# A change to a kernel

A Trainium2 kernel in raw Bass. Each change is traced through the code before it is run; then its result is given, and at the end why.

## The inputs

From the reference program:

~~~python
kernel_name = 'mk_lm_tower_d1_tok_ids1024_r4_ac8eb6'
~~~

The reference program's inputs, by name, type and shape:

~~~text
x: int32 [2, 2048]
L0_tok_emb: float32 [8000, 256]
L0_tok_wq: float32 [256, 256]
L0_tok_bq: float32 [256]
L0_tok_wk: float32 [256, 256]
L0_tok_bk: float32 [256]
L0_tok_wv: float32 [256, 256]
L0_tok_bv: float32 [256]
L0_tok_wo: float32 [256, 256]
L0_tok_bo: float32 [256]
L0_attn_f_in_w: float32 [1024, 256]
L0_attn_f_conv_w: float32 [512, 4]
L0_attn_f_conv_b: float32 [512]
L0_attn_f_xproj_w: float32 [48, 512]
L0_attn_f_dt_w: float32 [512, 16]
L0_attn_f_dt_b: float32 [512]
L0_attn_f_A_log: float32 [512, 16]
L0_attn_f_D: float32 [512]
L0_attn_f_out_w: float32 [256, 512]
L0_attn_b_in_w: float32 [1024, 256]
L0_attn_b_conv_w: float32 [512, 4]
L0_attn_b_conv_b: float32 [512]
L0_attn_b_xproj_w: float32 [48, 512]
L0_attn_b_dt_w: float32 [512, 16]
L0_attn_b_dt_b: float32 [512]
L0_attn_b_A_log: float32 [512, 16]
L0_attn_b_D: float32 [512]
L0_attn_b_out_w: float32 [256, 512]
L0_ffn_U1: float32 [256, 64]
L0_ffn_V1: float32 [64, 1024]
L0_ffn_b1: float32 [1024]
L0_ffn_U2: float32 [1024, 64]
L0_ffn_V2: float32 [64, 256]
L0_ffn_b2: float32 [256]
~~~

## The kernel

This version passes the check below. Parts that the changes do not touch are left out, as marked.

~~~python
# ... lines 1 to 5 stand in the diff
F32R = mybir.dt.float32r
I32 = mybir.dt.int32
U32 = mybir.dt.uint32
ALU = mybir.AluOpType
ACT = mybir.ActivationFunctionType
AX = mybir.AxisListType
P = 128
B, S, D = 2, 2048, 256
T = B * S
VOCAB = 8000
H, DK = 16, 16
HG = 4
G = B * H // HG
HP = HG // 2
PARTS = 2
WEIGHT_STEPS = [(0, 0, 0), (0, 0, 1), (1, 0, 0), (1, 0, 1), (0, 1, 0), (0, 1, 1)]
Q_PART = [0, 0, 1]
K_PART = [0, 1, 0]
KQ = DK * len(Q_PART)
KQM = KQ + PARTS
CH = 512
NC = S // CH
NT = S // P
KD = D // P
VW = 32
LN_EPS = 1e-5
DI, DS, DC, R = 512, 16, 4, 16
ND = DI // P
X_DT, X_B, X_C, X_DT2 = 0, 32, 64, 96
XPW = X_DT2 + R + 1
FF, RK = 1024, 64
ONE = 1
@contextmanager
def semaphores(nc):
    taken = []
    def sem(name, start=ONE):
        taken.append(nc.alloc_semaphore(name=name))
        if start:
            nc.sync.sem_inc(taken[-1], start)
        return taken[-1]
    yield sem
    nc.clear_and_free_semaphores(taken)
    nc.all_engine_barrier()
def identity(pool, tile, cleared, done):
    pool.memset(tile, 0.0).then_inc(cleared, 1)
# ... lines 51 to 57 stand in the diff
        def pb(name, shape, dt):
            return ctx.enter_context(nc.psum_tensor(name, shape, dt))
        ident = sb("p_ident", [P, P], FP32)
        w_sb = [sb(f"p_w{n}", [P, KD, D], FP32) for n in "qkv"]
        b_col = [sb(f"p_b{n}", [P, KD], FP32) for n in "qk"]
# ... lines 63 to 65 left out
        ids_f = sb("p_ids_f", [NI, 4, P], FP32)
        ids_t = sb("p_ids_t", [P, NI], U32)
        ids_c = sb("p_ids_c", [P, 2, 4], U32)
        rows = sb("p_rows", [P, 2, 4, D], FP32)
        w_parts = [sb(f"p_wp{n}", [P, PARTS, KD, D], F32R) for n in "qkv"]
# ... lines 71 to 77 stand in the diff
        cleared, ident_ok = sem("p_cleared"), sem("p_ident_ok")
        ids_step, ids_col, ids_ok = sem("ids_step"), sem("ids_col"), sem("ids_ok")
        ids_copied = sem("ids_copied")
        rows_in = [sem("rows_in0", 0), sem("rows_in1", 0)]
        ht_ps, ht_high, ht_ok = sem("ht_ps"), sem("ht_high"), sem("ht_ok")
        w_high, w_low = sem("w_high"), sem("w_low")
        mm_done = [sem("q_mm"), sem("k_mm")]
# ... lines 85 to 96 stand in the diff
                sp.dma_start(ids_i[:, :], x.rearrange("b (n p) -> (b n) p", p=P)).then_inc(ids_in, 16)
                for w, src in zip(w_sb, weights):
                    sp.dma_start(w[:, :, :], src.rearrange("(k p) n -> p k n", p=P)).then_inc(w_in, 16)
                for bc, src in zip(b_col, biases):
# ... lines 101 to 115 stand in the diff
                pool.wait_ge(ids_ok, ONE + 1)
                for n in range(B * NC):
                    buf = n % 2
                    if n >= 2:
                        pool.wait_ge(ht_ps, ONE + n - 1)
                    nc.gpsimd.tensor_copy(ids_c[:, buf], ids_t[:, n * 4:n * 4 + 4]).then_inc(ids_copied, 1)
                    pool.wait_ge(ids_copied, ONE + n + 1)
                    for t in range(4):
                        nc.gpsimd.indirect_dma_start(
                            rows[:, buf, t], None, emb,
                            bass.IndirectOffsetOnAxis(ids_c[:, buf, t:t + 1], 0)).then_inc(rows_in[buf], 16)
            @block.tensor
            def _(pe):
# ... lines 129 to 131 left out
                def turned(n):
                    buf = n % 2
                    pe.wait_ge(rows_in[buf], n // 2 * 64 + 64)
                    pe.wait_ge(ht_ok, ONE + n)
                    for t in range(4):
                        for k in range(KD):
                            last = nc.tensor.transpose(ps_t[:, k, t * P:(t + 1) * P],
                                                       rows[:, buf, t, k * P:(k + 1) * P], ident[:, :])
                    last.then_inc(ht_ps, 1)
                def products(out, stationary, moving, steps):
# ... lines 142 to 166 stand in the diff
                    act.wait_ge(ht_ps, ONE + n + 1)
                    nc.scalar.activation(hT[:, n % 2, 0], ps_t[:, :, :], ACT.Copy).then_inc(ht_high, 1)
                act.wait_ge(w_in, ONE + 96)
                for w in range(3):
                    nc.scalar.activation(w_parts[w][:, 0], w_sb[w][:, :, :], ACT.Copy).then_inc(w_high, 1)
                turned_high(0)
                for n in range(B * NC):
                    buf = n % 2
                    for a in range(2):
# ... lines 176 to 187 stand in the diff
                nc.vector.tensor_scalar(ids_f[:, 1], ids_f[:, 0], 0.0, float(VOCAB), ALU.is_lt, ALU.mult).then_inc(ids_step, 1)
                dve.wait_ge(ids_step, ONE + 2)
                nc.vector.tensor_tensor(ids_f[:, 2], ids_f[:, 0], ids_f[:, 1], ALU.add).then_inc(ids_step, 1)
                dve.wait_ge(ids_step, ONE + 3)
                nc.vector.tensor_scalar(ids_f[:, 3], ids_f[:, 2], float(VOCAB - 1), 0.0, ALU.min, ALU.max).then_inc(ids_step, 1)
                dve.wait_ge(ids_col, ONE + 1)
                nc.vector.tensor_copy(ids_t[:, :], ps_t[:, 0, 0:NI]).then_inc(ids_ok, 1)
                def turned_low(n):
                    dve.wait_ge(ht_high, ONE + n + 1)
                    nc.vector.tensor_tensor(hT[:, n % 2, 1], ps_t[:, :, :], hT[:, n % 2, 0].bitcast(FP32), ALU.subtract).then_inc(ht_ok, 1)
                dve.wait_ge(w_in, ONE + 96)
                for w in range(3):
# ... lines 200 to 216 stand in the diff
                        last = nc.vector.tensor_tensor(
                            v_all[:, b, g, c * 4:(c + 1) * 4],
# ... lines 219 to 240 stand in the diff
        ps_m = pb("a_ps_m", [P, MR, CH], FP32)
        ps_o = pb("a_ps_o", [P, CH], FP32)
# ... lines 243 to 259 stand in the diff
        ITEMS = HG * NT
# ... lines 261 to 267 stand in the diff
            return ps_s[:, slot(i) % SR]
        def maxed(r, b):
            return 2 * r + b // 2 + 1
        ps_n = ps_s[0:NM, NEG % SR, 0:P]
        def groups(eng, body):
            with eng.Fori(0, (G - 2) // 2) as i:
                for buf in range(2):
                    body(i * 2 + buf, buf, False)
            body(G - 2, 0, False)
            body(G - 1, 1, True)
        def groups_first(eng, body, hinted=False):
            body(0, 0, True, False)
            with nc.Fori(0, (G - 2) // 2, engines=[eng.engine], hint_back_edge=hinted) as i:
                body(i * 2 + 1, 1, False, False)
                body(i * 2 + 2, 0, False, False)
            body(G - 1, 1, False, True)
# ... lines 284 to 302 stand in the diff
                        for i in range(PARTS):
                            row = r * (P // 2) + KQ + i
                            dst = q_st[row:row + 1, buf, bass.ds(c, 1)].bitcast(FP32).rearrange("a c h (s n) -> a (c h s) n", n=P)
# ... lines 306 to 319 stand in the diff
                        sp.dma_start(o_scr[bass.ds(g, 1), h, :, bass.ds(c * CH, CH)].rearrange("g r s -> (g r) s"),
                                     o_sb[h * VW:h * VW + DK + 1, :]).then_inc(o_stored, 16)
                def body(g, buf, last):
                    with sp.Fori(1, NC) as c:
# ... lines 324 to 328 left out
                    if not last:
                        if not (isinstance(g, int) and g == G - 2):
                            sp.wait_ge(scored, ONE + (g + 1) * NC * ITEMS)
                            load(g + 2, buf)
                groups(sp, body)
                sp.wait_ge(o_stored, ONE + 16 * HG * G * NC)
            @block.gpsimd
            def _(pool):
                nc.gpsimd.memset(v_st[:, :, :, :, :], 0.0).then_inc(consts, 1)
                pool.wait_ge(consts, ONE + 1)
                nc.gpsimd.memset(v_st[:, :, :, :, DK:DK + 1], 1.0).then_inc(consts, 1)
# ... lines 340 to 342 left out
                for i, first in enumerate((P // 4, 3 * P // 4)):
                    nc.gpsimd.memset(k_st[first:first + P // 4, 1].bitcast(FP32), 1.0).then_inc(ones_ok, 1)
                    pool.wait_ge(ones_ok, ONE + i + 1)
                def stage_v(g, buf):
                    pool.nop(nofuse=True)
                    nc.gpsimd.tensor_copy(
                        v_st[:, buf, :, :, 0:DK],
                        v_all.rearrange("p b g t (h d) -> p (b g) t h d", d=DK)[:, bass.ds(g, 1)]
                        .rearrange("p g t h d -> p (g t) h d")).then_inc(v_staged, 1)
                def low(m):
                    pool.wait_ge(neg_h, ONE + m + 1)
                    pool.nop(nofuse=True)
                    nc.gpsimd.tensor_tensor(neg_rows[:, 1], neg_col[:, :], neg_rows[:, 0].bitcast(FP32), ALU.subtract).then_inc(neg_t, 1)
                stage_v(0, 0)
                low(0)
# ... lines 358 to 366 left out
            def _(pe):
                def max_free(m, i):
                    r, b = divmod(i, MR)
                    if r or not isinstance(m, int) or m:
                        pe.wait_ge(m_maxed, ONE + m * OPS + maxed(r - 1, b))
                def max_score(buf, c, i):
                    pair, st, tc, half = i // 32, i // 8 % 4, i // 2 % 4, i % 2
                    row = half * (P // 2)
                    nc.tensor.matmul(ps_m[:, i % MR], q_st[row:row + KQ, buf, c, pair, st * P:(st + 1) * P],
                                     k_st[row:row + KQ, buf, pair, tc * CH:(tc + 1) * CH],
                                     start=True, stop=True).then_inc(m_scored, 1)
                def max_blocks(m, buf, c, first, end, loads):
                    for i in range(first, end):
                        if i % 32 < 2 and loads is not None:
                            pe.wait_ge(loaded[buf][2 * (i // 32) + i % 2], ONE + loads)
                        max_free(m, i)
                        max_score(buf, c, i)
                def transpose_neg(m):
                    pe.wait_ge(neg_ok, ONE + m + 1)
                    nc.tensor.transpose(ps_n, neg[:, :], ident32[:, :]).then_inc(neg_ps, 1)
# ... lines 387 to 395 left out
                def turned_score(buf, c, t, h):
                    row = h % 2 * (P // 2)
                    nc.tensor.matmul(turned(HG * t + HEADS.index(h)), k_st[row:row + KQM, buf, h // 2, t * P:(t + 1) * P],
                                     q_st[row:row + KQM, buf, c, h // 2], start=True, stop=True).then_inc(scored, 1)
                def values(buf, t, half):
                    cols = slice(half * CH // 2, (half + 1) * CH // 2)
                    for h in range(HG):
                        last = nc.tensor.matmul(ps_o[h * VW:(h + 1) * VW, cols], v_st[:, buf, t, h],
                                                probs[:, t % PR, h, cols], start=t == 0 and half == 0, stop=t == NT - 1 and half == 1)
                    if half:
                        last.then_inc(pv_done, 1)
                def chunk(g, buf, c, v_buf, first, second, with_neg):
                    e = g * NC + c
                    pe.wait_ge(neg_in, ONE + 32 * PARTS * (e + 1))
                    loads = 16 * len(Q_PART) * (g + (3 if buf else 2))
                    for t in range(NT):
                        block, ahead = (first, 1) if t + EARLY < NT else (second, 2)
                        for j in range(HG):
                            i = HG * t + j
                            m = (i + HG * EARLY) % BLK
# ... lines 416 to 418 left out
                            if block is not None:
                                m_buf, m_c = block
                                if m_buf != buf and m_c == 0 and m % 32 < 2:
                                    pe.wait_ge(loaded[m_buf][2 * (m // 32) + m % 2], ONE + loads)
# ... lines 423 to 425 left out
                            if block is not None:
                                max_score(m_buf, m_c, m)
                            if j % 2 and (t >= LAG or v_buf is not None):
                                if j == 1:
                                    pe.wait_ge(exped, ONE + e * ITEMS + HG * (t - LAG + 1))
                                if j == 1 and t == LAG:
                                    pe.wait_ge(o_copied, ONE + e)
# ... lines 433 to 443 stand in the diff
                    following = [(buf, c) for c in range(NC)] + ([None] * 2 if last else [(1 - buf, 0), (1 - buf, 1)])
                    for c in range(NC):
                        chunk(g, buf, c, buf if c else None if first else 1 - buf, following[c + 1], following[c + 2],
                              following[c + 1] is not None)
                groups_first(pe, body, hinted=True)
                pe.wait_ge(exped, ONE + G * NC * ITEMS)
                for t in range(NT - LAG, NT):
                    for half in range(2):
                        values(1, t, half)
            @block.scalar
            def _(act):
                def copy_neg(m):
                    act.wait_ge(neg_ps, ONE + m + 1)
                    act.wait_ge(neg_in, ONE + 32 * PARTS * m)
                    nc.scalar.activation(neg_col[:, :], ps_n, ACT.Copy)
                    nc.scalar.activation(neg_rows[:, 0], ps_n, ACT.Copy).then_inc(neg_h, 1)
                def copy_out(e):
                    act.wait_ge(pv_done, ONE + NT * e)
                    act.wait_ge(o_stored, ONE + 16 * HG * (e - 1))
                    nc.scalar.activation(o_sb[:, :], ps_o[:, :], ACT.Copy).then_inc(o_copied, 1)
                def chunk(g, c, first, with_neg):
                    e = g * NC + c
                    for t in range(NT):
                        if t >= PR or not first:
                            act.wait_ge(pv_done, ONE + e * NT + t - PR + 1)
                        for j in range(HG):
                            i = HG * t + j
# ... lines 471 to 473 left out
                            nc.scalar.activation(probs[:, t % PR, HEADS[j]], turned(i), ACT.Exp, scale=float(DK) ** -0.5).then_inc(exped, 1)
                            if t == LAG - 1 and j == HG - 1 and not first:
                                copy_out(e)
                copy_neg(0)
                def body(g, buf, first, last):
                    chunk(g, 0, first, True)
                    with act.Fori(1, NC - 1 if last else NC) as c:
# ... lines 481 to 484 left out
                copy_out(G * NC)
            @block.vector
            def _(dve):
                def maxima(m):
                    for r in range(BLK // MR):
                        for b, wide in ((0, 2), (2, 2)):
                            i = MR * r + b
                            dve.wait_ge(m_scored, ONE + m * BLK + i + wide)
                            if i == 0:
                                dve.wait_ge(neg_ok, ONE + m)
                            nc.vector.reduce_max(mx[:, i:i + wide], ps_m[:, b:b + wide], AX.X).then_inc(m_maxed, 1)
                    dve.wait_ge(m_maxed, ONE + (m + 1) * OPS)
# ... lines 497 to 505 stand in the diff
    for t in range(4):
        last = nc.vector.bn_stats(stats[:, t], h[:, t])
    last.then_inc(step, 1)
    dve.wait_ge(step, ONE + 2 * n + 1)
    dve.nop(nofuse=True)
    for t in range(4):
        last = nc.vector.bn_aggr(mv[:, t], stats[:, t])
# ... lines 513 to 516 left out
    for t in range(4):
        last = nc.vector.tensor_scalar(xn[:, t], h[:, t], mv[:, t, 0:1], rstd[:, t:t + 1], ALU.subtract, ALU.mult)
    last.then_inc(xn_ok, 1)
def batch_chunks(eng):
    with eng.Fori(0, B) as b:
        with eng.Fori(0, NC // 2) as j:
            for buf in range(2):
                yield b, j * 2 + buf, b * NC + j * 2 + buf, buf
# ... lines 525 to 528 left out
NDA, NHS, NG, NBU = 9, 8, 5, 3
# ... lines 530 to 534 left out
def attention_out_and_mamba(nc, sem, o_scr, wo, bo, h_scr, dirs, win_t, xp_t, dtw_t, xn_scr, y_scr, c_scr, kept, ow_t):
    with ExitStack() as ctx, ExitStack() as ctx_out, ExitStack() as ctx_steps:
        def sb(name, shape, dt, held=None):
            return (held or ctx).enter_context(nc.sbuf_tensor("m_" + name, shape, dt))
        def ob(name, shape, dt):
            return ctx_out.enter_context(nc.sbuf_tensor("o_" + name, shape, dt))
        def pb(name, shape, dt):
            return ctx.enter_context(nc.psum_tensor("m_" + name, shape, dt))
        def s_(name):
            return sem("m_" + name, 0)
        STEPS = 2 * B * NC
# ... lines 546 to 596 left out
        stored, next_in = s_("stored"), s_("next_in")
# ... lines 598 to 605 left out
        ln_ok, e_ok, ones_ok = s_("ln_ok"), s_("e_ok"), s_("ones_ok")
# ... lines 607 to 609 left out
        PE_AT = {PROJ: (1, 1, 1, 1, 2, 2, 2, 2, 2, 2, 3, 4, 4, 4, 4, 4), YT: (4,), BT: (5,), YT + 1: (6,), DELTA: (6,),
# ... lines 611 to 627 left out
        parts = {j: len(PE_AT[j]) for j in PE_AT}
# ... lines 629 to 652 left out
        def evacuated(eng, f):
            u, j = order[f]
            if CONV <= j < YT:
                eng.wait_ge(conved, u * ND + j - CONV + 1)
            elif DELTA <= j < Z:
                eng.wait_ge(delta_ok, u * ND + j - DELTA + 1)
            else:
                eng.wait_ge(taken, takes[u, j])
# ... lines 661 to 685 left out
        def fill(s, j, part):
# ... lines 687 to 689 left out
            first, final = part == 0, part == parts[j] - 1
# ... lines 691 to 727 left out
            elif j < Z:
                dt = j - DELTA
                rows = slice(X_DT2, X_DT2 + R + 1) if dt % 2 else slice(X_DT, X_DT + R + 1)
# ... lines 731 to 739 left out
        def take(s, j):
# ... lines 741 to 756 left out
            elif j < PROJ:
                if j == YT and s > 2:
                    nc.scalar.wait_ge(stored, 16 * (s - 2))
                nc.scalar.activation(ysb[:, j - YT], bank, ACT.Copy).then_inc(taken, 1)
            elif j == PROJ:
                if s >= 2:
                    nc.scalar.wait_ge(c_out, 16 * (s - 1))
                nc.scalar.activation(proj[:, q], bank[0:XPW], ACT.Identity, bias=ones[0:XPW]).then_inc(taken, 1)
# ... lines 765 to 778 left out
        def softplus(s, half):
# ... lines 780 to 786 left out
            nc.scalar.wait_ge(e_ok, s * 2 + half + 1)
# ... lines 788 to 800 left out
        def take_conv(s, j):
# ... lines 802 to 809 left out
            nc.vector.scalar_tensor_tensor(out=ps_a[:, f % NA], in0=xh[:, dt, before:before + CH], scalar=conv_w[:, z, dt, DC - 2:DC - 1],
                                           in1=ps_a[:, f % NA], op0=ALU.mult, op1=ALU.add).then_inc(tapped, 1)
            nc.vector.wait_ge(tapped, s * ND + dt + 1)
            nc.vector.scalar_tensor_tensor(out=xc[:, q, dt], in0=xh[:, dt, HB:HB + CH], scalar=conv_w[:, z, dt, DC - 1:DC],
                                           in1=ps_a[:, f % NA], op0=ALU.mult, op1=ALU.add).then_inc(conved, 1)
# ... lines 815 to 826 left out
        def load_constants():
            load_win_x(0)
            load_win_z(0)
            for z, w in enumerate(dirs):
# ... lines 831 to 836 left out
                for first in (X_DT, X_DT2):
                    nc.sync.dma_start(wdt[first:first + R, z], dtw_t[z]).then_inc(w_in, 16)
                    nc.sync.dma_start(wdt[first + R:first + R + 1, z], w["dt_b"].rearrange("(o n) -> o n", o=1)).then_inc(w_in, 16)
        def make_skip(z):
            if z == 0:
                nc.vector.tensor_tensor(ones[:, :], ident[:, X_DT + R:X_DT + R + 1], ident[:, X_DT2 + R:X_DT2 + R + 1], ALU.add).then_inc(ones_ok, 1)
# ... lines 843 to 851 left out
        with nc.Block() as block:
            @block.sync
            def _(sp):
                sp.dma_start(o_w[:, :, :], wo.rearrange("(k p) n -> p k n", p=P)).then_inc(ow_in, 16)
                sp.dma_start(o_bias[:, :], bo.partition_broadcast(P)).then_inc(ow_in, 16)
                heads = P // DK
                for n in range(CHUNKS):
# ... lines 859 to 861 left out
                    for m in range(KD):
                        src = o_scr.rearrange("(b g) h r s -> b (g h) r s", b=B)[b, m * heads:(m + 1) * heads, :, c * CH:(c + 1) * CH]
                        sp.dma_start(o_in[:, buf, m], src[:, 0:DK]).then_inc(in_ok[buf], 16)
# ... lines 865 to 870 left out
            def _(pool):
# ... lines 872 to 875 left out
            def _(pe):
# ... lines 877 to 883 left out
                def spread_inverse(n):
                    b, c = n // NC, n % NC
                    rows = slice(c * B * H, (c + 1) * B * H)
                    heads = P // DK
                    for m in range(KD):
                        first = b * H + m * heads
# ... lines 890 to 892 left out
                def project(n):
                    if n >= 2:
                        pe.wait_ge(hh_ok, ONE + n - 1)
                    for t in range(4):
                        for k in range(KD):
                            last = nc.tensor.matmul(ps_h[:, n % 2, t], o_n[:, n % 2, k, t * P:(t + 1) * P], o_w[:, k],
                                                    start=k == 0, stop=k == KD - 1)
                    last.then_inc(h_ps, 1)
# ... lines 901 to 914 left out
            def _(act):
                rows = B * H
                for q in range(NC):
                    act.dma_start(sums[q * rows:(q + 1) * rows, :],
                                  o_scr[:, :, DK, q * CH:(q + 1) * CH].rearrange("g h s -> (g h) s")).then_inc(sums_in, 16)
# ... lines 920 to 945 left out
            def _(dve):
# ... lines 947 to 952 left out
                def norm(n):
# ... lines 954 to 957 left out
                    nc.vector.tensor_tensor(h[:, buf], ps_h[:, buf], o_bias[:, None, :].to_broadcast([P, 4, D]), ALU.add).then_inc(hh_ok, 1)
# ... lines 959 to 963 left out
                nc.vector.reduce_max(pick[:, :], ident.rearrange("p (c n) -> p n c", n=B * H), AX.X).then_inc(pick_ok, 1)
                dve.wait_ge(pick_ok, ONE + 1)
                nc.vector.tensor_copy(spread[:, :, :], pick[:, :, None].to_broadcast([P, B * H, DK])).then_inc(spread_ok, 1)
# ... lines 967 to 985 left out
        with nc.Block() as block:
            @block.sync
            def _(sp):
# ... lines 989 to 995 left out
                def store_y(s):
                    z, b, p, c = where(s)
                    sp.wait_ge(taken, takes[s + 2, YT + ND - 1])
                    sp.dma_start(y_scr[z][b, :, c * CH:(c + 1) * CH].rearrange("(k p) s -> p k s", p=P), ysb[:, :]).then_inc(stored, 16)
                load_xn(2)
                def load_next():
# ... lines 1002 to 1005 left out
                    sp.wait_ge(stored, 16 * (STEPS - NC))
# ... lines 1007 to 1030 left out
                sp.wait_ge(stored, 16 * STEPS)
                sp.wait_ge(next_in, 16 * 4)
            @block.gpsimd
            def _(pool):
                for dts in DU_AT.values():
                    make_du(0, dts)
                for t in range(LAST):
# ... lines 1038 to 1048 left out
                    if i == ND - 1 and p < NC - 1:
                        first = t % NHS - (ND - 1)
                        nc.gpsimd.tensor_copy(carry[:, n, :], hs[:, first:first + ND, 0 if z else CH - 1]).then_inc(carry_ok, 1)
# ... lines 1052 to 1054 left out
            def _(pe):
# ... lines 1056 to 1066 left out
                def add(t):
# ... lines 1068 to 1098 left out
            def _(act):
                act.wait_ge(ones_ok, 1)
# ... lines 1101 to 1131 left out
            def _(dve):
# ... lines 1133 to 1148 left out
                for t in range(LAST):
# ... lines 1150 to 1163 left out
                    nc.vector.tensor_tensor_scan(hs[:, t % NHS, rev], da[:, t % NDA, rev], ps_x[:, t % NX, rev],
                                                 carry[:, n, i:i + 1] if p else 0.0, ALU.mult, ALU.add).then_inc(h_ok, 1)
# ... lines 1166 to 1177 left out
def mamba_out_and_ffn(nc, sem, y_scr, kept, h_scr, u1, v1, b1, u2, v2, b2, out):
# ... lines 1179 to 1181 left out
    with ExitStack() as ctx:
        def sb(name, shape, dt):
            return ctx.enter_context(nc.sbuf_tensor("ffn_" + name, shape, dt))
        def pb(name, shape, dt):
            return ctx.enter_context(nc.psum_tensor("ffn_" + name, shape, dt))
# ... lines 1187 to 1222 left out
        stored = [s_("stored0"), s_("stored1")]
        def chunks(eng, body):
            with eng.Fori(0, NCH // 2 - 1) as i:
                for buf in range(2):
                    body(2 * i + buf, buf, 2)
            body(NCH - 2, 0, 1)
            body(NCH - 1, 1, 0)
        with nc.Block() as block:
            @block.sync
            def _(sp):
                def load(n):
                    b, c, buf = n // NC, n % NC, n % 2
                    if n > 2:
                        sp.wait_ge(h_ps[1], 2 + n - 1)
                    for z in range(2):
                        sp.dma_start(y[:, buf, z * ND:(z + 1) * ND],
                                     y_scr[z, b, :, c * CH:(c + 1) * CH].rearrange("(k p) s -> p k s", p=P)).then_inc(y_in[buf], 16)
                    if n >= 2:
                        sp.wait_ge(hb_ok, 2 + n - 1)
                    sp.dma_start(h[:, buf], h_scr[n * 4:n * 4 + 4].rearrange("t p d -> p t d")).then_inc(y_in[buf], 16)
                def store(n):
                    sp.wait_ge(res_ok, ONE + n + 1)
                    sp.dma_start(out[n * 4:n * 4 + 4].rearrange("t p d -> p t d"), res[:, n % 2]).then_inc(stored[n % 2], 16)
# ... lines 1246 to 1252 left out
                for buf in range(2):
                    sp.wait_ge(stored[buf], ONE + 16 * NCH // 2)
            @block.gpsimd
            def _(pool):
# ... lines 1257 to 1259 left out
            def _(pe):
                def project(n, buf, t, first=False):
                    half = t // 2
                    if t % 2 == 0:
                        if not first:
                            pe.wait_ge(y_in[buf], ONE + (n - buf) * 24 + 48 * buf)
                        pe.wait_ge(h_ok[half], ONE + n)
                    for k in range(NY):
                        turned = y_first[k // ND][:, k % ND, t * P:(t + 1) * P] if first else y[:, buf, k, t * P:(t + 1) * P]
                        last = nc.tensor.matmul(ps_h[:, t], turned, wo[:, k], start=k == 0, stop=k == NY - 1)
                    if t % 2:
                        last.then_inc(h_ps[half], 1)
# ... lines 1272 to 1278 left out
                def body(n, buf, left):
# ... lines 1280 to 1288 left out
                    def up(pair):
                        if pair == 1:
                            pe.wait_ge(res_ok, ONE + n)
                        for half in range(2):
                            m, rows = 2 * pair + half, slice(half * RK, (half + 1) * RK)
# ... lines 1294 to 1297 left out
                    def down(pair):
                        pe.wait_ge(g_ok, ONE + n * NF + 2 * pair + 2)
# ... lines 1300 to 1331 left out
            def _(act):
# ... lines 1333 to 1353 left out
                for half in range(2):
                    act.dma_start(wu1[:, :, half * RK:(half + 1) * RK], u1.rearrange("(k p) r -> p k r", p=P)).then_inc(w_in, 16)
                act.dma_start(bias1[:, :], b1.rearrange("(k p) -> p k", p=P), allow_slow_non_contiguous=True).then_inc(w_in, 16)
                for half in range(2):
                    act.dma_start(wv1[half * RK:(half + 1) * RK, :], v1).then_inc(w_in, 16)
                act.dma_start(wu2[:, :, :], u2.rearrange("(k p) r -> p k r", p=P)).then_inc(w_in, 16)
                for half in range(2):
                    act.dma_start(wv2[half * RK:(half + 1) * RK, :], v2).then_inc(w_in, 16)
# ... lines 1362 to 1367 left out
            def _(dve):
                def first_half(n, buf, first=False):
# ... lines 1370 to 1374 left out
                    nc.vector.tensor_tensor(h[:, buf, 0:2], ps_h[:, 0:2], h[:, buf, 0:2], ALU.add).then_inc(h_ok[0], 1)
# ... lines 1376 to 1379 left out
                def second_half(n, buf):
                    dve.wait_ge(h_ps[1], 2 + n + 1)
                    nc.vector.tensor_tensor(h[:, buf, 2:4], ps_h[:, 2:4], h[:, buf, 2:4], ALU.add).then_inc(h_ok[1], 1)
# ... lines 1383 to 1394 left out
                    for t in range(4):
                        last = nc.vector.tensor_scalar(xn[:, buf, t], h[:, buf, t], mv[:, t, 0:1], rstd[:, t:t + 1],
                                                       ALU.subtract, ALU.mult)
                    last.then_inc(xn_ok, 1)
                    dve.wait_ge(stored[buf], ONE + (n - buf) * 8)
                    nc.vector.tensor_tensor(res[:, buf], h[:, buf], bias2[:, None, :].to_broadcast([P, 4, D]),
                                            ALU.add).then_inc(hb_ok, 1)
                def finish(n, buf):
                    dve.wait_ge(hb_ok, 2 + n + 1)
                    dve.wait_ge(o_ps, ONE + n + 1)
                    nc.vector.tensor_tensor(res[:, buf], ps_o, res[:, buf], ALU.add).then_inc(res_ok, 1)
# ... lines 1406 to 1415 left out
                chunks(dve, body)
def lm_tower(nc, a, out):
    def scratch(name, shape, dt):
        return nc.dram_tensor(name, shape, dt, kind="Internal").ap()
    q_scr = scratch("q_scr", [PARTS, B, D, S], FP32)
    k_scr = scratch("k_scr", [PARTS, B, D, S], FP32)
    o_scr = scratch("o_scr", [G, HG, DK + 1, S], FP32)
    h_scr = scratch("h_scr", [T // P, P, D], FP32)
    xn_scr = scratch("xn_scr", [B, D, S], FP32)
    y_scr = scratch("y_scr", [2, B, DI, S], FP32)
    c_scr = scratch("c_scr", [2, DS, CH], FP32)
    names = ("in_w", "conv_w", "conv_b", "xproj_w", "dt_w", "dt_b", "A_log", "D", "out_w")
# ... lines 1428 to 1438 stand in the diff
        with semaphores(nc) as sem:
            attention_out_and_mamba(nc, sem, o_scr, a["L0_tok_wo"], a["L0_tok_bo"], h_scr,
                                    dirs, win_t, xp_t, dtw_t, xn_scr, y_scr, c_scr, kept, ow_t)
        with semaphores(nc) as sem:
# ... lines 1443 to 1445 left out
def laid_out(name, value):
    if name.endswith("_in_w") or name.endswith("_dt_w"):
        return value.T
    if name.endswith("_xproj_w"):
        rows = np.zeros((XPW, DI), value.dtype)
        for first, part in ((X_DT, slice(0, R)), (X_DT2, slice(0, R)), (X_B, slice(R, R + DS)), (X_C, slice(R + DS, R + 2 * DS))):
            rows[first:first + part.stop - part.start] = value[part]
        return rows.T.reshape(ND, P, XPW).transpose(1, 0, 2)
# ... lines 1454 to 1456 left out
def kernel(**inputs):
    import concourse.bacc as bacc
    from concourse.bass_utils import run_bass_kernel_spmd
# ... lines 1460 to 1465 left out
    out = nc.dram_tensor("out_0_dram", (B, S, D), FP32, kind="ExternalOutput").ap()
# ... lines 1467 to 1469 left out
~~~

## The check

Each version is built for the chip and then run in the instruction-level simulator with its race detector on. The run must end, and the outputs must be finite and agree with the reference within bounds. A version can fail by a data race, a semaphore race, a deadlock, NaN or inf, wrong values, a read of memory that it has not written, or a refusal by the build. The simulator fills memory that was never written with NaN and refuses most reads of bytes that still belong to an earlier tile. The race detector takes semaphore waits and drains, with what follows from them, as order. Queue order serves between TensorE's matmuls and transposes, except in the row-tile case below; on another engine it does not order a compute instruction's write after an earlier compute instruction's read, whatever the distance. It also counts as data races, when nothing orders them, two engines on one PSUM bank and 32-partition quadrant, reads included; two matmuls from different row tiles of one tiling mode into one bank and quadrant; and two Pool instructions in which different Q7 cores both read or both write the same 16 partitions, the cores being counted from each operand's start partition. A wait on an engine's compute instruction covers its earlier compute instructions. Most reads of SBUF or PSUM bytes last written under another tensor's name are refused, padding included.

## Change 1, to the kernel above

~~~diff
--- before.py
+++ after.py
@@ -1,5 +1,6 @@
 import concourse.bass as bass
 from concourse import mybir
+from collections import deque
 from contextlib import ExitStack, contextmanager
 import numpy as np
 FP32 = mybir.dt.float32
@@ -51,7 +52,27 @@
     pool.wait_ge(cleared, ONE + 1)
     pool.affine_select(out=tile, in_=tile, compare_op=ALU.not_equal, fill=1.0, base=0,
                        pattern=[[-1, tile.shape[1]]], channel_multiplier=1).then_inc(done, 1)
-def embed_and_project(nc, sem, x, emb, weights, biases, q_scr, k_scr, v_all):
+BLK = HG * NC * NC
+FIRST_PAIRS = {NC + 1: (0, 10), NC + 2: (10, 21), NC + 3: (21, BLK // 2)}
+class FirstBlock:
+    def __init__(self, sem, k_st, q_st, mx, neg):
+        self.k_st, self.q_st, self.mx, self.neg = k_st, q_st, mx, neg
+        self.loaded = [[sem(f"loaded{p}{h}") for h in range(HG)] for p in range(2)]
+        self.m_scored, self.m_maxed, self.neg_ok, self.ones_first = sem("m_scored"), sem("m_maxed"), sem("neg_ok"), sem("ones_first")
+        self.stored = [[sem(f"{n}_stored{p}") for p in range(2)] for n in "qk"]
+def load_heads(sp, at, q_scr, k_scr, g, buf, heads, parts=range(len(Q_PART))):
+    for h in heads:
+        first, pair = h % 2 * (P // 2), h // 2
+        for stack, scr, part in ((at.k_st, k_scr, K_PART), (at.q_st, q_scr, Q_PART)):
+            src = scr.rearrange("a b (g h d) s -> a (b g) h d s", h=HG, d=DK)
+            for i in parts:
+                rows = src[part[i], bass.ds(g, 1), h].rearrange("g d s -> (g d) s")
+                dst = stack[first + i * DK:first + (i + 1) * DK, buf].bitcast(FP32)
+                if stack is at.k_st:
+                    sp.dma_start(dst[:, pair], rows).then_inc(at.loaded[buf][h], 16)
+                else:
+                    sp.dma_start(dst[:, :, pair], rows.rearrange("d (c s) -> d c s", s=CH)).then_inc(at.loaded[buf][h], 16)
+def embed_and_project(nc, sem, at, x, emb, weights, biases, q_scr, k_scr, v_all):
     with ExitStack() as ctx:
         def sb(name, shape, dt):
             return ctx.enter_context(nc.sbuf_tensor(name, shape, dt))
@@ -71,7 +92,8 @@
         hT = sb("p_hT", [P, 2, PARTS, KD, CH], F32R)
         parts = [sb(f"p_parts{n}", [P, 2, PARTS, KD, CH], F32R) for n in "qk"]
         ps_t = pb("p_ps_t", [P, KD, CH], FP32)
-        ps_qk = [pb(f"p_ps_{n}", [P, KD, CH], FP32) for n in "qk"]
+        ps_qk = pb("p_ps_qk", [P, KD, CH], FP32)
+        ps_first = pb("p_ps_first", [P, 2, CH], FP32)
         ps_v = pb("p_ps_v", [P, 4, D], FP32)
         ids_in = sem("ids_in")
         w_in = sem("w_in")
@@ -85,12 +107,7 @@
         v_mm, v_ok = sem("v_mm"), sem("v_ok")
         high_ok = [sem("q_high"), sem("k_high")]
         parts_ok = [sem("q_parts"), sem("k_parts")]
-        stored = [[sem(f"{n}_stored{p}") for p in range(2)] for n in "qk"]
-        def chunks(eng):
-            with eng.Fori(0, B) as b:
-                with eng.Fori(0, NC // 2) as j:
-                    for buf in range(2):
-                        yield b, j * 2 + buf, b * NC + j * 2 + buf, buf
+        stored = at.stored
         with nc.Block() as block:
             @block.sync
             def _(sp):
@@ -101,15 +118,21 @@
                     sp.dma_start(bc[:, :], src.rearrange("(k p) -> p k", p=P),
                                  allow_slow_non_contiguous=True).then_inc(w_in, 16)
                 sp.dma_start(bv_row[:, :], biases[2].partition_broadcast(P)).then_inc(w_in, 16)
-                for b, c, n, buf in chunks(sp):
+                for n in range(B * NC):
+                    b, c, buf = n // NC, n % NC, n % 2
+                    if n == NC:
+                        for a in range(2):
+                            for half in range(2):
+                                sp.wait_ge(stored[a][half], ONE + 16 * PARTS * NC // 2)
+                        sp.wait_ge(at.ones_first, ONE + 2)
+                        load_heads(sp, at, q_scr, k_scr, 0, 0, range(2))
                     for a, scr in enumerate((q_scr, k_scr)):
                         sp.wait_ge(parts_ok[a], ONE + n + 1)
                         for i in range(PARTS):
-                            dst = scr[i, bass.ds(b, 1), :, bass.ds(c * CH, CH)].rearrange("b (k p) s -> p (b k) s", p=P)
+                            dst = scr[i, b, :, c * CH:(c + 1) * CH].rearrange("(k p) s -> p k s", p=P)
                             sp.dma_start(dst, parts[a][:, buf, i].bitcast(FP32)).then_inc(stored[a][buf], 16)
-                for a in range(2):
-                    for buf in range(2):
-                        sp.wait_ge(stored[a][buf], ONE + 16 * PARTS * B * NC // 2)
+                    if n == NC:
+                        load_heads(sp, at, q_scr, k_scr, 0, 0, range(2, HG))
             @block.gpsimd
             def _(pool):
                 identity(nc.gpsimd, ident[:, :], cleared, ident_ok)
@@ -142,25 +165,57 @@
                     for i, (part_s, part_m, k) in enumerate(steps):
                         last = nc.tensor.matmul(out, stationary(part_s, k), moving(part_m, k), start=i == 0, stop=i == len(steps) - 1)
                     return last
+                def project(n, a, m):
+                    buf = n % 2
+                    if m == 0:
+                        pe.wait_ge(ht_ok, ONE + n + 1)
+                        pe.wait_ge(parts_ok[1 - a], ONE + n + a)
+                    last = products(ps_qk[:, m], lambda i, k: w_parts[a][:, i, k, m * P:(m + 1) * P],
+                                    lambda i, k: hT[:, buf, i, k], WEIGHT_STEPS)
+                    if m == KD - 1:
+                        last.then_inc(mm_done[a], 1)
+                def value_rows(n, ts):
+                    buf = n % 2
+                    pe.wait_ge(v_ok, ONE + n)
+                    for t in ts:
+                        last = products(ps_v[:, t], lambda i, k: hT[:, buf, i, k, t * P:(t + 1) * P],
+                                        lambda i, k: w_parts[2][:, i, k], WEIGHT_STEPS)
+                    if ts[-1] == 3:
+                        last.then_inc(v_mm, 1)
+                def first_pair(p):
+                    i = 2 * p
+                    if i % 32 == 0:
+                        for half in range(2):
+                            pe.wait_ge(at.loaded[0][2 * (i // 32) + half], ONE + 32 * len(Q_PART))
+                    pe.wait_ge(at.m_maxed, ONE + p)
+                    pair, st, tc = i // 32, i // 8 % 4, i // 2 % 4
+                    for half in range(2):
+                        row = half * (P // 2)
+                        nc.tensor.matmul(ps_first[:, half], at.q_st[row:row + KQ, 0, 0, pair, st * P:(st + 1) * P],
+                                         at.k_st[row:row + KQ, 0, pair, tc * CH:(tc + 1) * CH],
+                                         start=True, stop=True).then_inc(at.m_scored, 1)
                 pe.wait_ge(ids_ok, ONE + 1)
                 turned(0)
                 pe.wait_ge(w_low, ONE + 3)
                 for n in range(B * NC):
-                    buf = n % 2
-                    pe.wait_ge(ht_ok, ONE + n + 1)
-                    for a in range(2):
-                        pe.wait_ge(parts_ok[a], ONE + n)
-                        for m in range(KD):
-                            last = products(ps_qk[a][:, m], lambda i, k: w_parts[a][:, i, k, m * P:(m + 1) * P],
-                                            lambda i, k: hT[:, buf, i, k], WEIGHT_STEPS)
-                        last.then_inc(mm_done[a], 1)
+                    pairs = deque(range(*FIRST_PAIRS.get(n, (0, 0))))
+                    def some(count):
+                        for _ in range(min(count, len(pairs))):
+                            first_pair(pairs.popleft())
+                    for m in range(KD):
+                        project(n, 0, m)
+                        some(1)
                     if n + 1 < B * NC:
                         turned(n + 1)
-                    pe.wait_ge(v_ok, ONE + n)
-                    for t in range(4):
-                        last = products(ps_v[:, t], lambda i, k: hT[:, buf, i, k, t * P:(t + 1) * P],
-                                        lambda i, k: w_parts[2][:, i, k], WEIGHT_STEPS)
-                    last.then_inc(v_mm, 1)
+                    some(1)
+                    value_rows(n, (0, 1))
+                    some(1)
+                    value_rows(n, (2, 3))
+                    some(2)
+                    for m in range(KD):
+                        project(n, 1, m)
+                        some(1)
+                    some(BLK)
             @block.scalar
             def _(act):
                 def turned_high(n):
@@ -176,12 +231,14 @@
                         act.wait_ge(mm_done[a], ONE + n + 1)
                         act.wait_ge(stored[a][buf], ONE + n // 2 * 16 * PARTS)
                         for m in range(KD):
-                            nc.scalar.activation(parts[a][:, buf, 0, m], ps_qk[a][:, m], ACT.Identity,
+                            nc.scalar.activation(parts[a][:, buf, 0, m], ps_qk[:, m], ACT.Identity,
                                                  bias=b_col[a][:, m:m + 1]).then_inc(high_ok[a], 1)
-                    if n + 1 < B * NC:
-                        turned_high(n + 1)
+                        if a == 0 and n + 1 < B * NC:
+                            turned_high(n + 1)
             @block.vector
             def _(dve):
+                for first in (P // 4, 3 * P // 4):
+                    nc.vector.memset(at.k_st[first:first + P // 4, 0].bitcast(FP32), 1.0).then_inc(at.ones_first, 1)
                 dve.wait_ge(ids_in, ONE + 16)
                 nc.vector.tensor_copy(ids_f[:, 0], ids_i[:, :]).then_inc(ids_step, 1)
                 dve.wait_ge(ids_step, ONE + 1)
@@ -200,17 +257,29 @@
                     dve.wait_ge(w_high, ONE + w + 1)
                     nc.vector.tensor_tensor(w_parts[w][:, 1], w_sb[w][:, :, :], w_parts[w][:, 0].bitcast(FP32), ALU.subtract).then_inc(w_low, 1)
                 turned_low(0)
+                def low(n, a):
+                    buf = n % 2
+                    for m in range(KD):
+                        dve.wait_ge(high_ok[a], ONE + KD * n + m + 1)
+                        last = nc.vector.scalar_tensor_tensor(
+                            out=parts[a][:, buf, 1, m], in0=ps_qk[:, m], scalar=b_col[a][:, m:m + 1],
+                            in1=parts[a][:, buf, 0, m].bitcast(FP32), op0=ALU.add, op1=ALU.subtract)
+                    last.then_inc(parts_ok[a], 1)
+                def first_maxima(p):
+                    dve.wait_ge(at.m_scored, ONE + 2 * p + 2)
+                    nc.vector.reduce_max(at.mx[:, 2 * p:2 * p + 2], ps_first[:, :, :], AX.X).then_inc(at.m_maxed, 1)
                 for n in range(B * NC):
-                    b, c, buf = n // NC, n % NC, n % 2
-                    for a in range(2):
-                        for m in range(KD):
-                            dve.wait_ge(high_ok[a], ONE + KD * n + m + 1)
-                            last = nc.vector.scalar_tensor_tensor(
-                                out=parts[a][:, buf, 1, m], in0=ps_qk[a][:, m], scalar=b_col[a][:, m:m + 1],
-                                in1=parts[a][:, buf, 0, m].bitcast(FP32), op0=ALU.add, op1=ALU.subtract)
-                        last.then_inc(parts_ok[a], 1)
+                    b, c = n // NC, n % NC
+                    pairs = deque(range(*FIRST_PAIRS.get(n, (0, 0))))
+                    def some(count):
+                        for _ in range(min(count, len(pairs))):
+                            first_maxima(pairs.popleft())
+                    some(1)
+                    low(n, 0)
+                    some(1)
                     if n + 1 < B * NC:
                         turned_low(n + 1)
+                    some(3)
                     dve.wait_ge(v_mm, ONE + n + 1)
                     for g in range(H // HG):
                         cols = slice(g * HG * DK, (g + 1) * HG * DK)
@@ -219,22 +288,25 @@
                             ps_v[:, :, cols],
                             bv_row[:, None, cols].to_broadcast([P, 4, HG * DK]), ALU.add)
                     last.then_inc(v_ok, 1)
-def attention(nc, sem, q_scr, k_scr, v_all, o_scr):
+                    some(2)
+                    low(n, 1)
+                    some(BLK)
+                dve.wait_ge(at.m_maxed, ONE + BLK // 2)
+                nc.vector.reduce_max(at.neg.rearrange("p (r a) -> p a r", r=2), at.mx.rearrange("p (a t r) -> p a r t", t=NC, r=2),
+                                     AX.X, negate=True).then_inc(at.neg_ok, 1)
+def attention(nc, sem, at, q_scr, k_scr, v_all, o_scr):
     with ExitStack() as ctx:
         def sb(name, shape, dt):
             return ctx.enter_context(nc.sbuf_tensor(name, shape, dt))
         def pb(name, shape, dt):
             return ctx.enter_context(nc.psum_tensor(name, shape, dt))
         SR, MR, PR, LAG = 3, 4, 4, 2
-        k_st = sb("a_k", [P, 2, HP, S], F32R)
-        q_st = sb("a_q", [P, 2, NC, HP, CH], F32R)
+        k_st, q_st = at.k_st, at.q_st
         v_st = sb("a_v", [P, 2, NT, HG, VW], FP32)
         probs = sb("a_probs", [P, PR, HG, CH], FP32)
         o_sb = sb("a_o", [P, CH], FP32)
         NM = HG * NC
-        BLK = NM * NC
-        mx = sb("a_mx", [P, BLK], FP32)
-        neg = sb("a_neg", [P, NM], FP32)
+        mx, neg = at.mx, at.neg
         neg_col = sb("a_neg_col", [NM, P], FP32)
         neg_rows = sb("a_neg_rows", [NM, PARTS, P], F32R)
         ps_s = pb("a_ps_s", [P, SR, CH], FP32)
@@ -243,17 +315,14 @@
         ident32 = sb("a_ident32", [P, P], FP32)
         a_cleared, ident32_ok = sem("a_cleared"), sem("a_ident32_ok")
         consts = sem("a_consts")
-        ones_first, ones_ok = sem("ones_first"), sem("ones_ok")
-        loaded = [[sem(f"loaded{p}{h}") for h in range(HG)] for p in range(2)]
+        ones_ok, loaded = sem("ones_ok"), at.loaded
         v_staged = sem("v_staged")
         scored = sem("scored")
         exped = sem("exped")
         pv_done = sem("pv_done")
         o_copied = sem("o_copied")
         o_stored = sem("o_stored")
-        m_scored = sem("m_scored")
-        m_maxed = sem("m_maxed")
-        neg_ok = sem("neg_ok")
+        m_scored, m_maxed, neg_ok = at.m_scored, at.m_maxed, at.neg_ok
         neg_h = sem("neg_h")
         neg_ps, neg_t, neg_in = sem("neg_ps"), sem("neg_t"), sem("neg_in")
         EARLY = 5
@@ -261,7 +330,6 @@
         HEADS = [1, 0, 3, 2]
         NEG = 54
         OPS = 2 * (BLK // MR)
-        FIRST_NEG = BLK + 8
         def slot(i):
             return i if i < NEG else i + 1
         def turned(i):
@@ -284,19 +352,8 @@
         with nc.Block() as block:
             @block.sync
             def _(sp):
-                def load(g, buf, heads=range(HG), parts=range(len(Q_PART))):
-                    for h in heads:
-                        first, pair = h % 2 * (P // 2), h // 2
-                        for stack, scr, part in ((k_st, k_scr, K_PART), (q_st, q_scr, Q_PART)):
-                            src = scr.rearrange("a b (g h d) s -> a (b g) h d s", h=HG, d=DK)
-                            for i in parts:
-                                rows = src[part[i], bass.ds(g, 1), h].rearrange("g d s -> (g d) s")
-                                dst = stack[first + i * DK:first + (i + 1) * DK, buf].bitcast(FP32)
-                                if stack is k_st:
-                                    sp.dma_start(dst[:, pair], rows).then_inc(loaded[buf][h], 16)
-                                else:
-                                    sp.dma_start(dst[:, :, pair], rows.rearrange("d (c s) -> d c s", s=CH)
-                                                 ).then_inc(loaded[buf][h], 16)
+                def load(g, buf):
+                    load_heads(sp, at, q_scr, k_scr, g, buf, range(HG))
                 def store_neg(m, buf, c):
                     sp.wait_ge(neg_t, ONE + m + 1)
                     for r in range(2):
@@ -306,14 +363,12 @@
                             sp.dma_start(dst, neg_rows[r * NM // 2:(r + 1) * NM // 2, i].bitcast(FP32)).then_inc(neg_in, 16)
                     sp.wait_ge(neg_in, ONE + 32 * PARTS * (m + 1))
                     sp.nop(nofuse=True)
-                first_parts, last_part = range(len(Q_PART) - 1), [len(Q_PART) - 1]
-                load(0, 0, [0, 1], first_parts)
-                sp.wait_ge(ones_first, ONE + 2)
-                load(0, 0, [0, 1], last_part)
-                load(0, 0, range(2, HG))
                 store_neg(0, 0, 0)
                 sp.wait_ge(ones_ok, ONE + 2)
                 load(1, 1)
+                for a in range(2):
+                    for buf in range(2):
+                        sp.wait_ge(at.stored[a][buf], ONE + 16 * PARTS * B * NC // 2)
                 def store_out(g, c):
                     sp.wait_ge(o_copied, ONE + g * NC + c + 1)
                     for h in range(HG):
@@ -433,11 +488,8 @@
                                 values(v_buf if t < LAG else buf, (t - LAG) % NT, j // 2)
                 pe.wait_ge(ident32_ok, ONE + 1)
                 pe.wait_ge(consts, ONE + 2)
-                loads = 16 * 2 * len(Q_PART)
-                for item in range(BLK + HG * EARLY):
-                    if item == FIRST_NEG:
-                        transpose_neg(0)
-                    max_blocks(item // BLK, 0, item // BLK, item % BLK, item % BLK + 1, loads if item < BLK else None)
+                transpose_neg(0)
+                max_blocks(1, 0, 1, 0, HG * EARLY, None)
                 def body(g, buf, first, last):
                     pe.wait_ge(v_staged, ONE + g + 1)
                     pe.nop(nofuse=True)
@@ -497,9 +549,7 @@
                     dve.wait_ge(neg_ps, ONE + m)
                     nc.vector.reduce_max(neg.rearrange("p (r a) -> p a r", r=2), mx.rearrange("p (a t r) -> p a r t", t=NC, r=2),
                                          AX.X, negate=True).then_inc(neg_ok, 1)
-                for first in (P // 4, 3 * P // 4):
-                    nc.vector.memset(k_st[first:first + P // 4, 0].bitcast(FP32), 1.0).then_inc(ones_first, 1)
-                with dve.Fori(0, G * NC) as m:
+                with dve.Fori(1, G * NC) as m:
                     maxima(m)
 def normalize(nc, dve, h, stats, mv, std, rstd, xn, sems, n):
     step, mv_ok, std_ok, xn_ok = sems
@@ -1428,11 +1478,13 @@
     dirs = [{n: a[f"L0_attn_{z}_{n}"] for n in names} for z in "fb"]
     win_t, xp_t, dtw_t, ow_t = ([w[n] for w in dirs] for n in ("in_w", "xproj_w", "dt_w", "out_w"))
     with nc.sbuf_tensor("v_all", [P, B, H // HG, NT, HG * DK], FP32) as v_all:
-        with semaphores(nc) as sem:
-            embed_and_project(nc, sem, a["x"], a["L0_tok_emb"], [a[f"L0_tok_w{n}"] for n in "qkv"],
+        with semaphores(nc) as sem, nc.sbuf_tensor("a_k", [P, 2, HP, S], F32R) as k_st, \
+                nc.sbuf_tensor("a_q", [P, 2, NC, HP, CH], F32R) as q_st, nc.sbuf_tensor("a_mx", [P, BLK], FP32) as mx, \
+                nc.sbuf_tensor("a_neg", [P, HG * NC], FP32) as neg:
+            at = FirstBlock(sem, k_st, q_st, mx, neg)
+            embed_and_project(nc, sem, at, a["x"], a["L0_tok_emb"], [a[f"L0_tok_w{n}"] for n in "qkv"],
                               [a[f"L0_tok_b{n}"] for n in "qkv"], q_scr, k_scr, v_all)
-        with semaphores(nc) as sem:
-            attention(nc, sem, q_scr, k_scr, v_all, o_scr)
+            attention(nc, sem, at, q_scr, k_scr, v_all, o_scr)
     with nc.sbuf_tensor("m_win", [P, KD, 2 * DI], FP32) as win, nc.sbuf_tensor("m_xn", [P, 2, KD, CH], FP32) as xn, \
             nc.sbuf_tensor("m_xc", [P, 2, ND, CH], FP32) as xc:
         kept = (win, xn, xc)
~~~

### Trace

1. Diff in order.
- New `BLK` = 64, `FIRST_PAIRS` = {5: (0,10), 6: (10,21), 7: (21,32)}, `FirstBlock` (tensors a_k, a_q, a_mx, a_neg and shared semaphores), `load_heads`.
- Embed PSUM: one `ps_qk`, new `ps_first`.
- Embed SP: static loop, loads of group 0 at n = 4, final `stored` waits removed.
- Embed PE: q, transpose, values, k, with score pairs between.
- Embed ACT: `turned_high` after q. Embed DVE: memsets of k_st, maxima, final `neg` reduction.
- Attention: SP loses the group 0 loads and gains the `stored` waits after `load(1, 1)`; PE starts at `transpose_neg(0)`; DVE runs `Fori(1, G * NC)`.
- `lm_tower`: one semaphore scope over both functions.

2. PSUM. `ps_t`, `ps_qk`, `ps_first`, `ps_v` take 2 banks each, 8 in all. SBUF in embed: v_all 32 KiB, a_k 32, a_q 32, and about 78 KiB of its own. That is near 175 KiB against about 208, so it fits. About 65 semaphores against the 256 on the core, of which some are reserved, also fit.

3. Is the shared `ps_qk` overwritten early? q of n waits `parts_ok[1]` >= 1+n, which is k of n-1 finished. k of n waits `parts_ok[0]` >= 2+n, which is q of n finished. DVE increments after waiting `high_ok` for both m, so the ACT reads are included. ACT and DVE touch bank m one after the other through `high_ok`. The handshake holds for n = 0, 4 and 7.

4. Does hT survive the move of `turned_high(n+1)`? It waits `ht_ps` of n+1, which PE issues after all products of n-1, the last readers of that half. PE needs `ht_ok` = 2+n for the next chunk, and DVE gives it after q of n. No cycle appears.

5. Group 0 loads. At n = 4 SP waits each `stored[a][half]` >= 1+64. Chunks 0 and 2 (or 1 and 3) give 2·2·16 = 64, so exactly batch 0 has landed. `ones_first` >= 3 places both memsets of rows 32..63 and 96..127 before the part that overwrites rows 32..47. Each `loaded[0][h]` receives 6·16 = 96, and PE waits 1+96 at i = 0 (n = 5) and at i = 32 (p = 16, n = 6). Rows 0..47 and 64..111 are all written before `first_pair` reads them.

6. Pair interleave, n = 5. PE: q m0, p0, q m1, p1, transpose, p2, values, p3, values, p4, p5, k m0, p6, k m1, p7, p8, p9. DVE: p0, low q, p1, turned_low, p2, p3, p4, v add, p5, p6, low k, p7 to p9. Can they block? p1 needs maximum 0. p2 needs maximum 1, which follows low q, and q is complete by then. p4 follows the second values group, and DVE waits for p4 before `v_mm`, which has already been incremented. p6 needs maximum 5, after the v add. p8 needs maximum 7, after low k, whose k m1 is issued. Every need points backward. Chunk 6 runs p10 to p20 the same way, and chunk 7 runs p21 to p31 without a transpose.

7. Score banks. The two halves are row tiles at rows 0 and 64, and they write different banks of `ps_first`. The next pair waits `m_maxed` >= 1+p. Two row tiles never meet in one bank.

8. Handover counts. Embed leaves `m_scored` = 1+64, `m_maxed` = 1+32 and `neg_ok` = 2. OPS is 32, so `maxima(1)` waits m_scored 1+64+2, `neg_ok` 2 and later `neg_ps` 2. `max_blocks(1, 0, 1, 0, 20, None)` waits m_maxed 1+32-1 and 1+32 in its first round, both already met, then values that DVE supplies. `transpose_neg(0)` finds `neg_ok` at 2. The old preamble also ran block 1 items 0 to 19 with c = 1. These counts agree.

9. The removed waits. Embed's SP used to end with all four `stored` semaphores at 1+16·2·8/2 = 129. Which DMAs are now unfinished, by order, at its end? ACT's last waits are `stored[a][0]` >= 1+96 at n = 6 and `stored[a][1]` >= 1+96 at n = 7; they cover chunks 0 to 5. The stores of chunks 6 and 7 out of p_parts have no completion wait before the `ExitStack` frees p_parts. The Trainium skill (DMA: Bandwidth & Descriptors) states that a DMA's completion is known only from the full increment of its semaphore, and that neither issue nor queue position gives it. A block-end meeting of engines would order compute engines but supplies no such wait for these stores on SP's queue.

10. Does attention write those bytes? With successive placement from the common base, the embed tensors before p_parts are: ident 512, w 6144, b_col 16, bias row 1024, ids_i 512 (these last two sizes are taken from their uses), ids_f 2048, ids_t 128, ids_c 32, rows 8192, w_parts 12288, hT 16384. The sum is 47280. Half 0 of q's parts then covers about 47280 to 55472. Attention: a_v to 16384, probs to 49152, o_sb to 51200, neg_col to 51712, neg_rows to 52736, ident32 to 53248. The tail of probs slot 3, o_sb, neg_col, neg_rows and ident32 lie over the source of chunk 6's q stores.

11. Is a writer held back? The waits for 129 are now after `store_neg(0, 0, 0)` and `load(1, 1)` on SP. `store_neg` itself needs `neg_t`, which follows ACT's write of neg_col and neg_rows in `copy_neg(0)`. That write waits `neg_ps` and `neg_in`, neither tied to `stored`. The identity's build is in omitted lines, but `neg_col` is printed and is enough. So chunk 6's DMA read of p_partsq and ACT's write of the reused bytes have no ordering edge. The timing gap is long, but the detector goes by order.

12. DRAM side. `load(1, 1)` reads group 1, in batch 0, already covered by the wait at n = 4. Groups 4 to 7 are read after the moved waits. That use is safe; only the source buffers lost their protection.

13. Weighing. Queue counts, banks, first writes and the interleave appear sound. The likely first report is a data race between the last store DMAs out of p_parts and attention's first writes over the freed space. It depends on the allocator reusing addresses in order and on block exit not awaiting DMAs, neither of which is printed, so a pass stays possible.

Verdict before the run: it fails with a data race (chance of passing: 39 in 100).

### Result

The version failed with a data race.

~~~text
RaceCondition: Single-core race (core 0)
WRITE(a_ident32) without proper synchronization with prior op READ(p_partsq) that updates q_stored0 to 129, but this WRITE only waited on q_stored0 >= 97. The prior op is SDMA packets on HWDGE queue of SP (qSPDynamicHW) engines 0,1,2,3,4,5,6,7,8,9,10,11,12,13,14,15 (#56 on engine 0).
Prior Instruction I-163 :  SP DMACopy out=[dt.float32@q_scr_set+1573888:[[2048, 128], [262144, 2], [1, 512]]] in=[dt.float32@p_partsq_set+1024:[[4096, 128], [512, 2], [1, 512]]] queue=qSPDynamicHW mode=Copy oob_is_err=True cce_op=AluOpType.bypass single_packet=False ant_dge_precooked=True  update:S[q_stored0]+=16
Current Instruction I-1839 :  PL Memset wait:S[a_consts]>=3 out=[dt.float32@a_ident32_set:[[128, 128], [1, 128]]] mode=Const constant=0  update:S[a_cleared]++1
~~~

## Trying a fix

Steps 9 to 11 found it. The DMA reading `p_partsq` at offset 1024 is chunk 6's q store, part 1, raising `q_stored0` to 129. Pool's `a_ident32` memset has only 97 behind it. All four totals must be awaited before `p_parts` is freed, not after `load(1, 1)`.

~~~diff
--- before.py
+++ after.py
@@ -134,4 +134,7 @@
                     if n == NC:
                         load_heads(sp, at, q_scr, k_scr, 0, 0, range(2, HG))
+                for a in range(2):
+                    for buf in range(2):
+                        sp.wait_ge(stored[a][buf], ONE + 16 * PARTS * B * NC // 2)
             @block.gpsimd
             def _(pool):
@@ -367,7 +370,4 @@
                 sp.wait_ge(ones_ok, ONE + 2)
                 load(1, 1)
-                for a in range(2):
-                    for buf in range(2):
-                        sp.wait_ge(at.stored[a][buf], ONE + 16 * PARTS * B * NC // 2)
                 def store_out(g, c):
                     sp.wait_ge(o_copied, ONE + g * NC + c + 1)
~~~

SP now reaches the end of embed's block only after all four semaphores stand at 129, so both source buffers are read out before attention reuses them. The memset's inherited 97 suggests that block exit carries such waits to Pool. The counts are reachable, and the early loads and score pairs remain. The main risk is a hidden fault in attention's handover, where the barrier after clearing semaphores is gone; the printed counts there agree. Chance of passing: 86 in 100.

The patched version passed the check.

The run confirms the cause and that no second fault shows in the simulator; the patched version was not run on a chip. The patch cures the fault and gives up the overlap of the last stores with `store_neg` and `load(1, 1)`. "All four totals must be awaited" is too strong: by step 10's layout only `q_stored0`'s needs the early wait. Keeping the other three late was not run.

## Why change 1 failed

The deciding rule comes from the Trainium skill's page on DMA bandwidth and descriptors: only the full semaphore increment shows that a DMA has finished. The end of a block supplies no such wait for SP's DMAs, such as these stores.

Before the change, SP's four waits closed its program inside `embed_and_project`.

The missing order is equally missing on a chip. Whether the read would in fact be late there, a whole chunk after its issue, is not run.

The trace in hindsight. The trace's verdict was right, and steps 9 and 10 decided it.

Step 4 is false at "PE needs `ht_ok` = 2+n for the next chunk": `project(n + 1, ...)` waits 3+n, while 2+n is what `turned(n + 1)` waits. Its conclusion stands.

Step 2's "About 65 semaphores" is too high: the printed names for this scope number 53.

Step 11 argued from ACT's write of `neg_col`; the message names Pool's memset of `a_ident32`, a victim step 10 lists, though the call is left out. Two sizes in step 10's layout were inferred from uses, because their declarations are left out. The failing run settles step 13's doubts about address reuse and block exit, and the patched version's pass agrees.

To carry over. When a final wait on store DMAs is moved past the end of the scope that owns their source buffers, compare the last value waited inside the scope with the final count, and look for new tensors written over the freed bytes before the moved wait.
